# A change to a kernel

A Trainium2 kernel in Tile. Each change is traced through the code before it is run; then its result is given, and at the end why.

## The inputs

From the reference program:

~~~python
kernel_name = 'mk_gnn_ffn_d1_gnn_r8_0d09bc'
_drawn_inputs = setup_inputs
def setup_inputs(seed: int=0):
    np.random.seed(seed)
    _w = jnp.asarray
    def _rec_inputs():
        import jax
        import jax.numpy as jnp
        _gk = jax.random.key(seed)
        x = -0.000125 + 0.9999 * jax.random.normal(jax.random.fold_in(_gk, 1), (8192, 512), jnp.float32)
        src = jax.random.randint(jax.random.fold_in(_gk, 2), (131072,), 0, 8192, jnp.int32)
        dst = jax.random.randint(jax.random.fold_in(_gk, 3), (131072,), 0, 8192, jnp.int32)
        _o = jnp.argsort(dst, stable=True)
        src = src[_o]
        dst = dst[_o]
        edge_weight = jax.random.uniform(jax.random.fold_in(_gk, 12), (131072,), jnp.float32, 0.0, 0.999998)
        return (x, src, dst, edge_weight)
    x, src, dst, edge_weight = _rec_inputs()
    def _L0_gnn_setup():
        import jax, jax.numpy as jnp
        import numpy as np
        N_NODES = 8192
        N_EDGES = 65536
        FEAT_DIM = 512
        EMBED_DIM = 512
        key = jax.random.key(seed)
        k1, k2, k3, k4, k5 = jax.random.split(key, 5)
        x = jax.random.normal(k1, (N_NODES, FEAT_DIM), dtype=jnp.float32)
        limit = float(np.sqrt(6.0 / (EMBED_DIM + FEAT_DIM)))
        weight = jax.random.uniform(k2, (EMBED_DIM, FEAT_DIM), dtype=jnp.float32, minval=-limit, maxval=limit)
        row = jax.random.randint(k3, (N_EDGES,), 0, N_NODES, dtype=jnp.int64)
        col = jax.random.randint(k4, (N_EDGES,), 0, N_NODES, dtype=jnp.int64)
        vals = jax.random.uniform(k5, (N_EDGES,), dtype=jnp.float32)
        return {'x': x, 'weight': weight, 'row': row, 'col': col, 'vals': vals}
    _L0_gnn_all = _L0_gnn_setup()
    _L0_gnn_in = {k: v for k, v in _L0_gnn_all.items() if k in ('weight',)}
    del _L0_gnn_all
    def _L0_ffn_setup():
        import jax, jax.numpy as jnp
        import numpy as np
        MARK_AX = 0
        OP_MUL = 1
        OPCODE_BASE = 2
        ALU_LO, ALU_HI = (64, 80)
        AX_CARRY_LO, AX_CARRY_HI = (96, 112)
        OUTPUT_LO, OUTPUT_HI = (128, 144)
        NIB_A, NIB_B, RESULT, OP_START = (0, 1, 2, 3)
        GE_DIM = 160
        N_POS = 8
        N_LAYERS = 7
        OPCODE = 27
        def _decode_nibble(x16):
            return jnp.argmax(x16 > 0.5, axis=-1).astype(x16.dtype)
        key = jax.random.key(seed)
        k1, k2, k3 = jax.random.split(key, 3)
        x_bd = jax.random.uniform(k1, (4, 1024, 512), dtype=jnp.float32)
        W = jax.random.normal(k2, (N_LAYERS, GE_DIM, GE_DIM), dtype=jnp.float32) * 0.05
        b = jax.random.normal(k3, (N_LAYERS, GE_DIM), dtype=jnp.float32) * 0.01
        return {'x_bd': x_bd, 'W': W, 'b': b}
    _L0_ffn_all = _L0_ffn_setup()
    _L0_ffn_in = {k: v for k, v in _L0_ffn_all.items() if k in ('W', 'b')}
    del _L0_ffn_all
    return {'x': x, 'src': src, 'dst': dst, 'edge_weight': edge_weight, 'L0_gnn_weight': _L0_gnn_in['weight'], 'L0_ffn_W': _L0_ffn_in['W'], 'L0_ffn_b': _L0_ffn_in['b']}
def setup_inputs(seed=0):
    import zlib
    import numpy as np
    out = dict(_drawn_inputs(seed))
    spreads = {}
    factors = {}
    for name, (base, spread) in spreads.items():
        noise = np.random.default_rng([zlib.crc32(name.encode()), seed]).standard_normal(out[name].shape)
        drawn = base * np.exp(spread * noise) if base else spread * noise
        out[name] = jnp.asarray(drawn.astype(out[name].dtype))
    for name, factor in factors.items():
        out[name] = (out[name] * factor).astype(out[name].dtype)
    return out
~~~

## The kernel

This version passes the check below. Parts that the changes do not touch are left out, as marked.

~~~python
from contextlib import ExitStack
import concourse.bass as bass
import concourse.tile as tile
from concourse import mybir
from concourse.masks import make_identity
from concourse._compat import with_exitstack
F32 = mybir.dt.float32
BF16 = mybir.dt.bfloat16
I32 = mybir.dt.int32
I16 = mybir.dt.int16
AF = mybir.ActivationFunctionType
OP = mybir.AluOpType
AX = mybir.AxisListType
PSUM = bass.MemoryType.PSUM
DRAM = bass.MemoryType.DRAM
PE, DVE, ACT = mybir.EngineType.PE, mybir.EngineType.DVE, mybir.EngineType.Activation
EPS = 1e-5
ROUND = float(1 << 23)
MARK_AX, OP_MUL = 0, 1
OPVAL = 2 + 27
NIBBLES = 64
OUTPUT = 128
RESULT = 2
GE_IN = (0, 1, 3 + 27)
NPOS = 2
@with_exitstack
def tile_gnn_ffn(
    ctx: ExitStack,
    tc: tile.TileContext,
    x: bass.AP,
    src: bass.AP,
    dst: bass.AP,
    edge_weight: bass.AP,
    gnn_wT: bass.AP,
    ffn_wT: bass.AP,
    ffn_bT: bass.AP,
    out: bass.AP,
):
    nc = tc.nc
    P = 128
    N, D = x.shape
    E = src.shape[0]
    NB = N // P
    EC = E // P
    KD = D // P
    L, GE, _ = ffn_wT.shape
    GB = GE - P
    G = 4
    U, NG, SLOTS = 8, 4, 32
    GC, GQ, CAP, SUB = 8, 8, 40, 2
    GR = EC // GC
    NQ = GR // GQ
    CG = GC * GQ
    HALF = CAP // 2
    LOWS, DSTS, BITS = 8, 13, 10
    LOW = LOWS + DSTS
    FT = EC // NB + 1
    QA, CARRY = 7, 128
    TILES = (6, FT - 6)
    KEEPS = tuple(n * P // 2 for n in TILES)
    ROWS = (QA * GQ * HALF, CARRY + (NQ - QA) * GQ * HALF)
    NEEDS = (KEEPS[0] + CARRY, KEEPS[1])
    GS = 4
    STEP, SLOW, SHARE = 3, 4, 0.5
    assert E % P == 0 and D == 512 and NB == 64 and N <= 1 << DSTS and LOW + BITS <= 31
    assert N % (P * U) == 0 and GB * NG == P and all(NB * n % GS == 0 for n in TILES)
    ctx.enter_context(nc.allow_non_contiguous_dma(reason="small constants"))
    const = ctx.enter_context(tc.tile_pool(name="const", bufs=1))
    dram = ctx.enter_context(tc.tile_pool(name="dram", bufs=1, space=DRAM))
    h_rows = dram.tile([N, D], F32, name="h_rows")
    x1_rows = dram.tile([N, D], F32, name="x1_rows")
    def rows_of(ap, b, n):
        return ap[b * P : (b + n) * P, :].rearrange("(b p) d -> p b d", p=P)
    ident = const.tile([P, P], F32, name="ident")
    make_identity(nc, ident)
    ones = const.tile([P, P], F32, name="ones")
    nc.gpsimd.memset(ones, 1.0)
    eps = const.tile([P, 1], F32, name="eps")
    nc.gpsimd.memset(eps, EPS)
    lanes = const.tile([P, P], F32, name="lanes")
    nc.gpsimd.iota(lanes, pattern=[[1, P]], base=0, channel_multiplier=0,
                   allow_small_or_imprecise_dtypes=True)
    before = const.tile([P, P], F32, name="before")
    nc.gpsimd.iota(before, pattern=[[1, P]], base=0, channel_multiplier=-1,
                   allow_small_or_imprecise_dtypes=True)
    nc.vector.tensor_scalar(before, before, 0.0, None, op0=OP.is_gt)
    rev = const.tile([P, U, 64], F32, name="rev")
    nc.gpsimd.iota(rev, pattern=[[0, U * 4], [-1, 16]], base=16, channel_multiplier=0,
                   allow_small_or_imprecise_dtypes=True)
    steps = const.tile([P, U * NPOS, 16], F32, name="steps")
    nc.gpsimd.iota(steps, pattern=[[0, U * NPOS], [1, 16]], base=0, channel_multiplier=0,
                   allow_small_or_imprecise_dtypes=True)
    misfit = const.tile([1, 1], F32, name="misfit")
    flags = const.tile([1, 2], I32, name="flags")
    slots = const.tile([P, 2, U // 2, SLOTS], F32, name="slots")
    nc.gpsimd.iota(slots, pattern=[[0, U], [1, SLOTS]], base=0, channel_multiplier=0,
                   allow_small_or_imprecise_dtypes=True)
    vts = []
    for i in range(2):
        vt = const.tile([P, U * NPOS, GB], F32, name=f"vt{i}")
        nc.gpsimd.memset(vt, 0.0)
        vts.append(vt)
    at_dst = [const.tile([P, n], I32, name=f"at_dst{i}") for i, n in enumerate(KEEPS)]
    at_row = [const.tile([P, n], F32, name=f"at_row{i}") for i, n in enumerate(KEEPS)]
    at_w = [const.tile([P, n], F32, name=f"at_w{i}") for i, n in enumerate(KEEPS)]
    v_all = const.tile([P, NB * NPOS, 3], F32, name="v_all")
    over = const.tile([P, NB], F32, name="over")
    cols_all = const.tile([P, NB, 16 * NPOS], F32, name="cols_all")
    mine = const.tile([P, U // 2], F32, name="mine")
# ... lines 110 to 112 left out
    w_z = const.tile([P, L - 1, NG, P], F32, name="w_z")
    nc.gpsimd.memset(w_z, 0.0)
    AHEAD = 7
    pass_ctx = ExitStack()
    gp = pass_ctx.enter_context(tc.tile_pool(name="gp", bufs=6))
    mp = pass_ctx.enter_context(tc.tile_pool(name="mp", bufs=AHEAD + 2))
    ps_g = pass_ctx.enter_context(tc.tile_pool(name="ps_g", bufs=3, space=PSUM))
    ps_j = pass_ctx.enter_context(tc.tile_pool(name="ps_j", bufs=1, space=PSUM))
    main_ctx = ExitStack()
    xp1 = main_ctx.enter_context(tc.tile_pool(name="xp1", bufs=2))
    gw = xp1.tile([P, KD, D], F32, name="xg")
    nc.scalar.dma_start(gw, gnn_wT.rearrange("(k p) e -> p k e", p=P))
    w_a = const.tile([P, L, GE], F32, name="w_a")
    w_b = const.tile([P, L, GE], F32, name="w_b")
    w_in = const.tile([P, 1, GE], F32, name="w_in")
    wo_a = const.tile([P, 1, GB], F32, name="wo_a")
    wo_b = const.tile([P, 1, GB], F32, name="wo_b")
    b_a = const.tile([P, L], F32, name="b_a")
    b_b = const.tile([P, L], F32, name="b_b")
    b_out = const.tile([P, 1], F32, name="b_out")
    nc.gpsimd.memset(wo_a, 0.0)
    nc.gpsimd.memset(wo_b, 0.0)
    def rstd_of(pool, var_ap, n, name):
        r = pool.tile([P, n], F32, name=name)
        nc.scalar.activation(r, var_ap, AF.Sqrt, bias=eps)
        nc.vector.reciprocal(r, r)
        return r
    sort_ctx = ExitStack()
    ec = sort_ctx.enter_context(tc.tile_pool(name="ec", bufs=1))
    cells_a = ec.tile([P, max(ROWS)], F32, name="cells_a")
    cells_w = ec.tile([P, max(ROWS)], F32, name="cells_w")
    blk = ec.tile([P, NQ, GC, GQ], BF16, name="blk")
    val_a = ec.tile([P, NQ, GC, GQ], F32, name="val_a")
    val_w = ec.tile([P, NQ, GC, GQ], F32, name="val_w")
    each = ec.tile([P, NB, GQ], BF16, name="each")
    nc.gpsimd.iota(each, pattern=[[1, NB], [0, GQ]], base=0, channel_multiplier=0,
                   allow_small_or_imprecise_dtypes=True)
    lots = ec.tile([P, 2, HALF], BF16, name="lots")
    nc.gpsimd.iota(lots, pattern=[[1, 2], [2, HALF]], base=0, channel_multiplier=0,
                   allow_small_or_imprecise_dtypes=True)
    par = ec.tile([P, CG], F32, name="par")
    nc.gpsimd.iota(par.rearrange("p (a b) -> p a b", b=2), pattern=[[0, CG // 2], [1, 2]],
                   base=0, channel_multiplier=0, allow_small_or_imprecise_dtypes=True)
    above = ec.tile([P, P], BF16, name="above")
    nc.vector.tensor_copy(above, before)
    eye = ec.tile([P, P], BF16, name="eye")
    nc.vector.tensor_copy(eye, ident)
    nil = ec.tile([P, GQ * CAP], BF16, name="nil")
    nc.gpsimd.memset(nil, 0.0)
    found = ec.tile([1, 8], F32, name="found")
    good = ec.tile([1, 8], F32, name="good")
# ... lines 164 to 172 left out
    def spread_weights():
        nc.scalar.copy(wo_a[:, 0, 0:1], w_a[:, L - 1, RESULT : RESULT + 1])
        nc.scalar.copy(wo_b[:, 0, 0:1], w_b[:, L - 1, RESULT : RESULT + 1])
        for g in range(NG):
            gs = slice(GB * g, GB * (g + 1))
            nc.scalar.copy(w_z[gs, 1:, g, :], w_b[gs, 1 : L - 1, 0:P])
            nc.scalar.copy(w_z[GB * g : GB * g + 3, 0, g, :], w_in[GB * g : GB * g + 3, 0, 0:P])
    with tc.tile_pool(name="ld", bufs=1) as ld:
        src_i = ld.tile([P, EC], I32, name="src_i")
        dst_i = ld.tile([P, EC], I32, name="dst_i")
        w_f = ld.tile([P, EC], F32, name="w_f")
        low = ld.tile([P, EC], I32, name="low")
        nc.sync.dma_start(src_i, src.rearrange("(p t) -> p t", p=P))
        nc.sync.dma_start(dst_i, dst.rearrange("(p t) -> p t", p=P))
        nc.sync.dma_start(w_f, edge_weight.rearrange("(p t) -> p t", p=P))
        def by_chunk(ap):
            return ap.rearrange("p (c q g) -> p q c g", c=GC, q=NQ)
# ... lines 190 to 196 left out
        nc.vector.tensor_copy(val_w, by_chunk(w_f))
    def cut(n, parts):
        return [slice(n * i // parts, n * (i + 1) // parts) for i in range(parts)]
    def chunk(ck, ps_c, q, col, parts):
        hot = ck.tile([P, GC, NB, GQ], BF16, name="hot")
        for cs in cut(GC, parts):
            n = cs.stop - cs.start
            nc.vector.tensor_tensor(
# ... lines 205 to 208 left out
        p_base = ps_c.tile([P, NB, GQ], F32, name="p_base")
        for c in range(GC):
            nc.tensor.matmul(p_base, above, hot[:, c], start=(c == 0), stop=(c == GC - 1))
        cum = ck.tile([P, GC, NB, GQ], BF16, name="cum")
        nc.scalar.copy(cum[:, 0], p_base)
        yield STEP, 0
        for c in range(1, GC):
            nc.vector.tensor_tensor(cum[:, c], cum[:, c - 1], hot[:, c - 1], OP.add)
        for cs in cut(GC, parts):
            nc.vector.tensor_tensor(cum[:, cs], cum[:, cs], hot[:, cs], OP.mult)
        yield STEP, 2
        p_rank = ps_c.tile([P, GC, NB // GC, GQ], F32, name="p_rank")
# ... lines 221 to 225 left out
        rank = ck.tile([P, GC, GQ], F32, name="rank")
        nc.vector.tensor_reduce(rank, p_rank.rearrange("p c b g -> p c g b"), AX.X, OP.add)
        slot = ck.tile([P, CG, 1], BF16, name="slot")
        nc.vector.tensor_tensor(slot[:, :, 0], rank.rearrange("p c g -> p (c g)"), par, OP.add)
        at = ck.tile([P, CG, 2, HALF], BF16, name="at")
        ready = {}
        def prepare(c0):
# ... lines 233 to 235 left out
            n0 = c0 * GQ
            for cs in cut(n, max(1, parts * SUB // GC)):
                cs = slice(n0 + cs.start, n0 + cs.stop)
                m = cs.stop - cs.start
# ... lines 240 to 243 left out
            blocks = ck.tile([P, SUB, GQ, NB], F32, name="blocks", bufs=2)
            nc.scalar.copy(blocks, hot[:, c0 : c0 + SUB].rearrange("p c b g -> p c g b"))
            put = ck.tile([P, n, 2, 2, HALF], F32, name="put", bufs=2)
            for i, val in enumerate((val_a, val_w)):
                for cs in cut(SUB, min(parts, SUB)):
                    m = (cs.stop - cs.start) * GQ
                    v = val[:, q, c0 + cs.start : c0 + cs.stop, :].rearrange(
# ... lines 251 to 258 left out
        p_c = ps_c.tile([P, GQ, 2, HALF], F32, name="p_c")
# ... lines 260 to 262 left out
        for c0 in range(0, GC, SUB):
            blocks, put = ready.pop(c0)
            for k in range(SUB * GQ):
                c, g = divmod(k, GQ)
                last = c0 + SUB == GC and k == SUB * GQ - 1
                for h in range(2):
                    nc.tensor.matmul(p_c[h * NB : (h + 1) * NB, g], blocks[:, c, g, :], put[:, k, h],
                                     start=False, stop=last)
            prepare(c0 + 2 * SUB)
            if c0 + SUB < GC:
# ... lines 273 to 276 left out
    def squeeze(part, sq, ps_q, parts):
        ROW, KEEP, NEED = ROWS[part], KEEPS[part], NEEDS[part]
        word = sq.tile([P, ROW], I32, name="word", bufs=2)
        free = sq.tile([P, ROW], F32, name="w2", bufs=2)
        dist = sq.tile([P, ROW], F32, name="w2", bufs=2)
        far = sq.tile([P, ROW], I32, name="go")
        nc.vector.tensor_scalar(free, cells_a[:, :ROW], 0.0, None, op0=OP.is_equal)
        for cs in cut(ROW, parts):
            nc.vector.tensor_tensor_scan(
                dist[:, cs], free[:, cs], free[:, cs],
                dist[:, cs.start - 1 : cs.start] if cs.start else 0.0, op0=OP.add, op1=OP.max)
        empty = sq.tile([P, 2], F32, name="empty")
# ... lines 289 to 295 left out
        p_n = ps_q.tile([1, 2, P], F32, name="p_n", bufs=1)
        for i in range(2):
            nc.tensor.matmul(p_n[:, i, :], empty[:, i : i + 1], ident, start=True, stop=True)
        nc.vector.tensor_scalar(free, free, -1.0, 1.0, op0=OP.mult, op1=OP.add)
        for cs in cut(ROW, parts):
            nc.vector.tensor_tensor(dist[:, cs], dist[:, cs], free[:, cs], OP.mult)
        nc.vector.tensor_copy(word, cells_a[:, :ROW])
        yield SLOW, SHARE
        nc.vector.tensor_copy(far, dist)
        for cs in cut(ROW, parts):
            nc.vector.scalar_tensor_tensor(word[:, cs], far[:, cs], LOW, word[:, cs],
                                           op0=OP.logical_shift_left, op1=OP.bitwise_or)
# ... lines 308 to 325 left out
        for bit in range(LOW, LOW + BITS):
# ... lines 327 to 329 left out
            go = sq.tile([P, ROW], I32, name="go")
            nc.vector.tensor_scalar(go[:, : m + s], word[:, : m + s], 31 - bit, 31,
                                    op0=OP.logical_shift_left, op1=OP.arith_shift_right)
            stay = sq.tile([P, ROW], I32, name="word", bufs=2)
            w2 = sq.tile([P, ROW], F32, name="w2", bufs=2)
            nc.scalar.copy(w2[:, :n], wt[:, :n])
            for cs in cut(n, parts):
                nc.vector.scalar_tensor_tensor(stay[:, cs], go[:, cs], -1, word[:, cs],
                                               op0=OP.bitwise_xor, op1=OP.bitwise_and)
            yield SLOW, SHARE
            for to, of in ((stay, word), (w2, wt)):
                for cs in cut(m, parts):
                    ds = slice(cs.start + s, cs.stop + s)
                    nc.vector.copy_predicated(to[:, cs], go[:, ds], of[:, ds])
            word, wt = stay, w2
            yield SLOW, SHARE
        FULL, REST = divmod(KEEP, P)
        WIDE = KEEP + REST
        fld = sq.tile([P, max(ROWS)], I32, name="go")[:, :NEED]
        row_f = sq.tile([P, WIDE], F32, name="row_f")
        dst_f = sq.tile([P, WIDE], F32, name="dst_f")
        w_c = sq.tile([P, WIDE], F32, name="w_c")
# ... lines 352 to 355 left out
        nc.vector.tensor_scalar(row_f[:, :KEEP], fld[:, :KEEP], -1.0, None, op0=OP.add)
        fld = sq.tile([P, max(ROWS)], I32, name="go")[:, :NEED]
        nc.vector.tensor_scalar(fld[:, :KEEP], word[:, :KEEP], LOWS, (1 << DSTS) - 1,
                                op0=OP.logical_shift_right, op1=OP.bitwise_and)
        nc.vector.tensor_copy(dst_f[:, :KEEP], fld[:, :KEEP])
        if REST:
            for f in (row_f, dst_f, w_c):
                nc.vector.tensor_copy(f[:, KEEP:], f[:, KEEP - REST : KEEP])
        if part == 0:
            nc.vector.tensor_scalar(fld[:, KEEP:], word[:, KEEP:NEED], (1 << LOW) - 1, None,
                                    op0=OP.bitwise_and)
            nc.vector.tensor_copy(cells_a[:, :CARRY], fld[:, KEEP:])
            nc.vector.tensor_copy(cells_w[:, :CARRY], wt[:, KEEP:NEED])
        yield SLOW, SHARE
        for f, to in ((dst_f, at_dst[part]), (row_f, at_row[part]), (w_c, at_w[part])):
            for k0 in range(0, WIDE // P, 4):
                ks = range(k0, min(k0 + 4, WIDE // P))
                p_f = ps_q.tile([P, 4, P], F32, name="p_f")
                for k in ks:
                    nc.tensor.transpose(p_f[:, k - k0, :], f[:, k * P : (k + 1) * P], ident)
                n = min(FULL, k0 + 4) - k0
                nc.scalar.copy(to[:, k0 * P : (k0 + n) * P],
                               p_f[:, :n].rearrange("p k b -> p (k b)"))
                if FULL in ks:
                    for h in range(2):
                        hs = slice(h * NB, (h + 1) * NB)
                        nc.scalar.copy(to[hs, FULL * P :], p_f[hs, FULL - k0, hs])
            yield SLOW, SHARE
    def order(part):
        qs, col, fine = (range(QA), 0, 1) if part == 0 else (range(QA, NQ), CARRY, GC)
        with tc.tile_pool(name="ck", bufs=1) as ck, \
                tc.tile_pool(name="ps_c", bufs=1, space=PSUM) as ps_c:
            for q in qs:
                yield from chunk(ck, ps_c, q, col, fine)
                col += GQ * HALF
        with tc.tile_pool(name="sq", bufs=1) as sq, \
                tc.tile_pool(name="ps_q", bufs=2, space=PSUM) as ps_q:
            yield from squeeze(part, sq, ps_q, fine)
    def project():
        pairs, parts = {}, {}
        def load(b0):
            if b0 < NB:
                t = gp.tile([P, GS, D], F32, name="g")
                nc.sync.dma_start(t[:, 0:2], rows_of(x, b0, 2))
                pairs[b0] = t
        def scale(b0):
            t = pairs[b0]
            mv = mp.tile([P, 2, 2], F32, name="mv_h", bufs=2)
            for j in range(2):
                st = mp.tile([P, 6], F32, name="st_h", bufs=2)
                nc.vector.bn_stats(st, t[:, j])
                nc.vector.bn_aggr(mv[:, j, :], st)
            rstd = rstd_of(mp, mv[:, :, 1], 2, "rstd_h")
            nmr = mp.tile([P, 2], F32, name="nmr_h", bufs=2)
            nc.vector.scalar_tensor_tensor(nmr, mv[:, :, 0], -1.0, rstd, op0=OP.mult, op1=OP.mult)
            for j in range(2):
                nc.scalar.activation(t[:, 2 + j], t[:, j], AF.Identity, bias=nmr[:, j : j + 1],
                                     scale=rstd[:, j : j + 1])
        def turn(b):
            t = pairs[b - b % 2]
            if b % 2 == 0:
                parts[b] = gp.tile([P, GS, D], F32, name="g")
            p_t = ps_g.tile([P, D], F32, name="p_g")
            for k in range(KD):
                nc.tensor.transpose(p_t[:, k * P : (k + 1) * P],
                                    t[:, 2 + b % 2, k * P : (k + 1) * P], ident)
            nc.scalar.copy(parts[b - b % 2][:, b % 2], p_t)
        load(0)
        load(2)
        scale(0)
        turn(0)
        for b in range(NB):
            if b % 2 == 0 and b + 2 < NB:
                scale(b + 2)
            if b + 1 < NB:
                turn(b + 1)
            if b % 2 == 1:
                load(b + 3)
            t = parts[b - b % 2]
            p_h = ps_g.tile([P, D], F32, name="p_g")
            for k in range(KD):
                nc.tensor.matmul(p_h, t[:, b % 2, k * P : (k + 1) * P], gw[:, k, :],
                                 start=(k == 0), stop=(k == KD - 1))
            nc.scalar.copy(t[:, 2 + b % 2], p_h)
            if b % 2:
                nc.sync.dma_start(rows_of(h_rows, b - 1, 2), t[:, 2:4])
                del pairs[b - 1], parts[b - 1]
            yield
    NBUF = [NB * n // GS for n in TILES]
    hots = {}
    p_j = ps_j.tile([1, 2, GS], F32, name="p_j")
    def places(n):
        part, n = (0, n) if n < NBUF[0] else (1, n - NBUF[0])
        at = []
        for t in range(n * GS, (n + 1) * GS):
            b, k = divmod(t, TILES[part])
            at.append(k // 2 * P + k % 2 * NB + b)
        return part, at
    def rows_for(n):
        g = gp.tile([P, GS, D], F32, name="g")
        part, at = places(n)
        for k, i in enumerate(at):
            nc.gpsimd.indirect_dma_start(
                out=g[:, k, :], out_offset=None, in_=h_rows,
                in_offset=bass.IndirectOffsetOnAxis(ap=at_dst[part][:, i : i + 1], axis=0))
        return g
    def hots_for(n):
        if n >= sum(NBUF):
            return
        hot = mp.tile([P, GS, P], F32, name="hot")
        part, at = places(n)
        for k, i in enumerate(at):
            nc.vector.tensor_scalar(hot[:, k, :], lanes, at_row[part][:, i : i + 1],
                                    at_w[part][:, i : i + 1], op0=OP.is_equal, op1=OP.mult)
        hots[n] = hot
    man_ctx = ExitStack()
    man_ctx.enter_context(tc.manual_schedule(engines={PE, DVE, ACT}))
    first, second, heads = order(0), order(1), project()
    LEAD = 2
    due, early = LEAD, 0
    for b, _ in enumerate(heads):
        while first and due <= b + 1:
            step = next(first, None)
            if step is None:
                first = None
            else:
                due += step[1]
        if first is None and early < AHEAD:
            hots_for(early)
            early += 1
    assert first is None
    for n in range(early, AHEAD):
        hots_for(n)
    spread_weights()
    quads = [slice(GB * g, GB * (g + 1)) for g in range(NG)]
    def layers(fp, ps_a, ps_s, v, T):
        ha = hb = None
        for i in range(L - 1):
            p_b = ps_s.tile([P, T], F32, name="p_b")
            p_a = ps_a.tile([P, NG, T], F32, name="p_a")
            last_hb, last_ha = hb, ha
            hb = fp.tile([P, T], F32, name="hb")
            ha = fp.tile([P, NG, T], F32, name="ha")
            def evict_b():
                nc.vector.tensor_scalar(hb, p_b, b_b[:, i : i + 1], 0.0, op0=OP.add, op1=OP.max)
            def evict_a():
                nc.scalar.activation(ha, p_a, AF.Relu, bias=b_a[:, i : i + 1])
            if i == 0:
                for g in range(NG):
                    r = slice(GB * g, GB * g + 3)
                    nc.tensor.matmul(p_b[quads[g], :], w_in[r, 0, P:GE], v[r, :], start=True,
                                     stop=True)
                evict_b()
                for g in range(NG):
                    nc.tensor.matmul(p_a[:, g, :], w_z[:, 0, g, :], v, start=True, stop=True)
                evict_a()
                yield
                continue
            for g in range(NG):
                nc.tensor.matmul(p_b[quads[g], :], w_b[quads[g], i, P:GE], last_hb[quads[g], :],
                                 start=True, stop=False)
            for g in range(NG):
                nc.tensor.matmul(p_b[quads[g], :], w_a[:, i, P:GE], last_ha[:, g, :],
                                 start=False, stop=True)
            evict_b()
            fa, fh = p_a.rearrange("p g t -> p (g t)"), last_ha.rearrange("p g t -> p (g t)")
            for c in range(0, NG * T, 512):
                cs = slice(c, min(c + 512, NG * T))
                nc.tensor.matmul(fa[:, cs], w_a[:, i, 0:P], fh[:, cs], start=True, stop=False)
            for g in range(NG):
                nc.tensor.matmul(p_a[:, g, :], w_z[:, i, g, :], last_hb, start=False,
                                 stop=((g + 1) * T % 512 == 0 or g == NG - 1))
            evict_a()
            yield
        p_r = ps_s.tile([P, T], F32, name="p_b")
        for g in range(NG):
            nc.tensor.matmul(p_r[quads[g], :], wo_b[quads[g], 0, :], hb[quads[g], :],
                             start=True, stop=False)
        for g in range(NG):
            nc.tensor.matmul(p_r[quads[g], :], wo_a[:, 0, :], ha[:, g, :], start=False, stop=True)
        rr = fp.tile([P, T], F32, name="rr", bufs=1)
        nc.vector.tensor_copy(rr, p_r)
        yield rr
    def one_hot(fp, p_t, rows, n):
        res = fp.tile([P, n, 1], F32, name="res")[:rows]
        nc.vector.tensor_scalar(res[:, :, 0], p_t, b_out[:rows], 0.0, op0=OP.add, op1=OP.max)
        nc.vector.tensor_scalar(res, res, 15.0, ROUND, op0=OP.min, op1=OP.add)
        nc.vector.tensor_scalar(res, res, -ROUND, None, op0=OP.add)
        add = fp.tile([P, n, 16], F32, name="add", bufs=1)[:rows]
        nc.vector.tensor_tensor(add, steps[:rows, :n, :], res.to_broadcast([rows, n, 16]),
                                OP.is_equal)
        return add
    def ffn(fp, ps_a, ps_s, u, b0, n, xu, mv, early=False):
        us, Q = slice(b0, b0 + n), n // 2
        T = Q * SLOTS
        rstd = rstd_of(fp, mv[:, :, 1], n, "rstd_f")
        nmr = fp.tile([P, n], F32, name="nmr_f")
        nc.vector.scalar_tensor_tensor(nmr, mv[:, :, 0], -1.0, rstd, op0=OP.mult, op1=OP.mult)
        up = fp.tile([P, n], F32, name="up_f")
        nc.vector.tensor_scalar(up, rstd, 1.0, None, op0=OP.add)
        yield
        ln = fp.tile([P, n, P], F32, name="ln", bufs=1)
# ... lines 558 to 562 left out
        both = fp.tile([P, n], F32, name="both")
        mask = fp.tile([P, n], F32, name="mask")
        slot = fp.tile([P, n], F32, name="slot")
        nc.vector.tensor_tensor(both, ln[:, :, MARK_AX], ln[:, :, OP_MUL], OP.min)
        nc.vector.tensor_scalar(mask, both, 0.5, None, op0=OP.is_ge)
        p_k = ps_s.tile([P, n], F32, name="p_v")
        nc.tensor.matmul(p_k, before, mask, start=True, stop=True)
        hit = fp.tile([P, n, 64], F32, name="hit", bufs=1)
        nib = fp.tile([P, 2, n, NPOS], F32, name="nib", bufs=1)
        rest = fp.tile([P, 2, n, NPOS], F32, name="rest", bufs=1)
# ... lines 573 to 591 left out
        pick = fp.tile([P, 2, Q, SLOTS], F32, name="pick")
# ... lines 593 to 596 left out
        p_v = ps_s.tile([P, Q, SLOTS], F32, name="p_v")
# ... lines 598 to 602 left out
        v = fp.tile([P, T], F32, name="v", bufs=1)
        nc.vector.tensor_copy(v, p_v.rearrange("p q s -> p (q s)"))
        yield
        p_k = ps_s.tile([P, 2, P], F32, name="p_v")
        for h in range(2):
            nc.tensor.transpose(p_k[:T, h, :], pick[:, h].rearrange("p q s -> p (q s)"), ident)
        back = fp.tile([P, 2, P], F32, name="back")
        nc.scalar.copy(back[:T], p_k[:T])
        left = list(range(n))
        def settle(k):
            for j in left[:k]:
                nc.scalar.activation(xu[:, j, :], xu[:, j, :], AF.Identity,
                                     bias=nmr[:, j : j + 1], scale=up[:, j : j + 1])
            del left[:k]
        end = OUTPUT + 16 * NPOS
        rr = None
        for rr in layers(fp, ps_a, ps_s, v, T):
            if rr is None:
                if left:
                    settle(n // 4)
                    if early and not left:
                        nc.sync.dma_start(rows_of(out, b0, n)[:, :, end:], xu[:, :, end:])
                yield
        assert not left
        yield
        p_t = ps_s.tile([P, NG, GB], F32, name="p_v")
        nc.tensor.transpose(p_t[:T].rearrange("p g f -> p (g f)"), rr, ident)
        add = one_hot(fp, p_t[:T, :, 0], T, NG)
        apart = fp.tile([P, 2, Q, 16 * NPOS], F32, name="apart", bufs=1)
# ... lines 632 to 638 left out
        p_o = ps_s.tile([P, 2, Q, 16 * NPOS], F32, name="p_v")
# ... lines 640 to 643 left out
        colq = cols.rearrange("p (q h) c -> p h q c", h=2)
        for h in range(2):
            nc.vector.scalar_tensor_tensor(colq[:, h], p_o[:, h], 2.0, colq[:, h], op0=OP.mult,
                                           op1=OP.add)
        if early:
            nc.sync.dma_start(rows_of(out, b0, n)[:, :, :end], xu[:, :, :end])
        else:
            nc.sync.dma_start(rows_of(out, b0, n), xu)
        nc.vector.tensor_copy(cols_all[:, us, :], cols)
        yield
    def again():
        T = U // 2 * P
        with tc.tile_pool(name="fa", bufs=1) as fa, tc.tile_pool(
            name="ps_fa", bufs=1, space=PSUM
        ) as ps_a, tc.tile_pool(name="ps_fs", bufs=1, space=PSUM) as ps_s:
            for u in range(NB // U):
                us = slice(u * U, (u + 1) * U)
                vt = vts[u % 2]
                nc.vector.tensor_copy(vt[:, :, 0:3],
                                      v_all[:, u * U * NPOS : (u + 1) * U * NPOS, :])
                vk = vt.rearrange("p (k g) f -> p k (g f)", g=NG)
                p_v = ps_s.tile([P, NG, P], F32, name="p_v")
                for k in range(NG):
                    nc.tensor.transpose(p_v[:, k, :], vk[:, k, :], ident)
                v = fa.tile([P, T], F32, name="v")
                nc.vector.tensor_copy(v, p_v)
                rr = None
                for rr in layers(fa, ps_a, ps_s, v, T):
                    pass
                p_t = ps_s.tile([P, NG, P], F32, name="p_v")
                for k in range(NG):
                    nc.tensor.transpose(p_t[:, k, :], rr[:, k * P : (k + 1) * P], ident)
                add = one_hot(fa, p_t.rearrange("p k (g f) -> p (k g) f", g=NG)[:, :, 0], P, U * NPOS)
                addv = add.rearrange("p (j s) i -> p j (s i)", s=NPOS)
                nc.vector.tensor_tensor(
                    addv, addv, over[:, us].rearrange("p (j o) -> p j o", o=1).to_broadcast(
                        [P, U, 16 * NPOS]), OP.mult)
                cols = cols_all[:, us, :]
                nc.vector.scalar_tensor_tensor(cols, addv, 2.0, cols, op0=OP.mult, op1=OP.add)
                nc.sync.dma_start(rows_of(out, u * U, U)[:, :, OUTPUT : OUTPUT + 16 * NPOS], cols)
    def fetch(gp, dst_ap, row_ap, w_ap):
        g = gp.tile([P, D], F32, name="g1")
        nc.gpsimd.indirect_dma_start(
            out=g, out_offset=None, in_=h_rows,
            in_offset=bass.IndirectOffsetOnAxis(ap=dst_ap, axis=0))
        hot = gp.tile([P, P], F32, name="hot1")
        nc.vector.tensor_scalar(hot, lanes, row_ap, w_ap, op0=OP.is_equal, op1=OP.mult)
        return hot, g
    def stats(fp, xj, mvj):
        st6 = fp.tile([P, 6], F32, name="st6")
        nc.vector.bn_stats(st6, xj)
        nc.vector.bn_aggr(mvj, st6)
    def blocks_of(part):
        for b in range(NB):
            p_g = ps_g.tile([P, D], F32, name="p_g")
            for k in range(TILES[part]):
                m, i = divmod(b * TILES[part] + k, GS)
                if i == 0:
                    n = m + part * NBUF[0]
                    hots_for(n + AHEAD)
                    hot, g = hots.pop(n), rows_for(n)
                    nc.tensor.matmul(p_j[:, part, :], hot[:, GS - 1, :].bitcast(BF16)[:, 1:2],
                                     g.rearrange("p k d -> p (k d)").bitcast(BF16).rearrange(
                                         "p (k d) -> p k d", k=GS)[:, :, 1],
                                     start=(m == 0), stop=(m == NBUF[part] - 1))
                nc.tensor.matmul(p_g, hot[:, i, :], g[:, i, :], start=(k == 0),
                                 stop=(k == TILES[part] - 1))
                yield b, k, p_g
    def begin():
        AFTER = 2
        late_at, due = (NBUF[0] - AHEAD) * GS - 1, 0
        def load(b0):
            t = xp1.tile([P, G, D], F32, name="xg")
            nc.sync.dma_start(t, rows_of(x, b0, G))
            return t
        def add(b, p_g):
            xg = xs[b // G]
            nc.vector.tensor_add(xg[:, b % G, :], xg[:, b % G, :], p_g)
            if b % 2:
                h = b % G
                nc.sync.dma_start(rows_of(x1_rows, b - 1, 2), xg[:, h - 1 : h + 1, :])
        xs, last = {0: load(0)}, None
        for b, k, p_g in blocks_of(0):
            t = b * TILES[0] + k
            if k == AFTER and b % G == 0 and b + G < NB:
                xs[b // G + 1] = load(b + G)
            if k == AFTER and last:
                add(*last)
            if k == TILES[0] - 1:
                last = (b, p_g)
            if t == due:
                due += next(second, (NB * FT,))[0]
            if t == late_at:
                for _ in second:
                    pass
        return lambda: add(*last)
    def evenly():
        AFTER = 3
        units = [(b, U) for b in range(0, NB - U, U)] + [(NB - U, U // 2), (NB - U // 2, U // 2)]
        unit_of = {b0 + j: (u, j) for u, (b0, n) in enumerate(units) for j in range(n)}
        with tc.tile_pool(name="xp", bufs=3) as xp, tc.tile_pool(name="fp", bufs=2) as fp, \
                tc.tile_pool(name="ps_a", bufs=1, space=PSUM) as ps_a, \
                tc.tile_pool(name="ps_s", bufs=1, space=PSUM) as ps_s:
            def load(u):
                if u < len(units):
                    b0, n = units[u]
                    xus[u] = xp.tile([P, n, D], F32, name="xu")
                    mvs[u] = fp.tile([P, n, 2], F32, name="mv_f")
                    for j in range(0, n, G):
                        nc.sync.dma_start(xus[u][:, j : j + G, :], rows_of(x1_rows, b0 + j, G))
            def block(b, p_g):
                u, j = unit_of[b]
                xj = xus[u][:, j, :]
                nc.vector.tensor_add(xj, xj, p_g)
                stats(fp, xj, mvs[u][:, j, :])
                if j == units[u][1] - 1:
                    works.append(ffn(fp, ps_a, ps_s, u, *units[u], xus.pop(u), mvs.pop(u),
                                     early=(u == len(units) - 1)))
            def step():
                if works and next(works[0], works) is works:
                    works.pop(0)
            xus, mvs, works, last = {}, {}, [], None
            load(0)
            for b, k, p_g in blocks_of(1):
                u, j = unit_of[b]
                if k == AFTER:
                    if j == 0:
                        load(u + 1)
                    if last:
                        block(*last)
                if k == TILES[1] - 1:
                    last = (b, p_g)
                every = 5 if units[u][1] == U else 2
                if (j * TILES[1] + k) % every == every - 1:
                    step()
            block(*last)
            while works:
                step()
    rest = begin()
    sort_ctx.close()
    rest()
    main_ctx.close()
    def anyhow():
        REC, NCH, AHEAD, LOADED = 3, 4, 1, 8
        CW = EC // NCH
        MT = EC + NB
        recs = dram.tile([P * MT, REC], I32, name="recs")
        rec_rows = recs.rearrange("(p t) r -> p (t r)", p=P)
        offs = const.tile([1, MT], I32, name="offs")
        with tc.tile_pool(name="gs", bufs=1) as gs, tc.tile_pool(name="rk", bufs=3) as rk, \
                tc.tile_pool(name="ps_sort", bufs=1, space=PSUM) as ps_sort:
            rec = gs.tile([P, EC, REC], I32, name="rec")
            blk = gs.tile([P, EC], BF16, name="blk_g")
            pos = gs.tile([P, EC], F32, name="pos")
            base = gs.tile([P, NB], F32, name="base")
            zeros = gs.tile([P, max(CW, NB)], BF16, name="zeros")
            src_i = gs.tile([P, EC], I32, name="src_g")
            dst_i = gs.tile([P, EC], I32, name="dst_g")
            w_f = gs.tile([P, EC], F32, name="w_g")
            nc.sync.dma_start(src_i, src.rearrange("(p t) -> p t", p=P))
            nc.sync.dma_start(dst_i, dst.rearrange("(p t) -> p t", p=P))
            nc.sync.dma_start(w_f, edge_weight.rearrange("(p t) -> p t", p=P))
            zrow = gs.tile([P, 1, MT // 4], I32, name="zrow")
            nc.gpsimd.memset(zrow, 0)
            nc.scalar.dma_start(rec_rows.rearrange("p (q k) -> p q k", q=4 * REC),
                                zrow.to_broadcast([P, 4 * REC, MT // 4]))
            nc.gpsimd.memset(zeros, 0.0)
            nc.gpsimd.memset(pos, 0.0)
            nc.vector.tensor_scalar(rec[:, :, 0], src_i, 7, None, op0=OP.logical_shift_right)
            nc.vector.tensor_copy(blk, rec[:, :, 0])
            nc.vector.tensor_scalar(src_i, src_i, P - 1, None, op0=OP.bitwise_and)
            nc.gpsimd.tensor_copy(rec[:, :, 0].bitcast(F32), src_i)
            nc.gpsimd.tensor_copy(rec[:, :, 1], w_f.bitcast(I32))
            nc.gpsimd.tensor_copy(rec[:, :, 2], dst_i)
            cnt = gs.tile([P, NB], F32, name="cnt")
            same = gs.tile([P, EC], BF16, name="same")
# ... lines 820 to 822 left out
            p_pre = ps_sort.tile([P, 2, NB], F32, name="p_pre")
            nc.tensor.matmul(p_pre[:, 0, :], before, cnt, start=True, stop=True)
            nc.tensor.matmul(p_pre[:, 1, :], ones, cnt, start=True, stop=True)
            nt_i = gs.tile([P, NB], I32, name="nt_i")
            nt = gs.tile([P, NB], F32, name="nt")
            end = gs.tile([P, NB], F32, name="end")
            first = gs.tile([P, NB], F32, name="first")
# ... lines 830 to 836 left out
            tiles_f = gs.tile([NB, MT], F32, name="tiles_f")
            nc.gpsimd.iota(tiles_f, pattern=[[1, MT]], base=0, channel_multiplier=0,
                           allow_small_or_imprecise_dtypes=True)
            p_end = ps_sort.tile([NB, 1], F32, name="p_end")
            nc.tensor.matmul(p_end, end[0:1, :], ones[0:1, 0:1], start=True, stop=True)
            end_c = gs.tile([NB, 1], F32, name="end_c")
            nc.vector.tensor_copy(end_c, p_end)
            nc.vector.tensor_scalar(tiles_f, tiles_f, end_c, None, op0=OP.is_ge)
            for c in range(0, MT, 512):
                n = min(512, MT - c)
                p_off = ps_sort.tile([1, 512], F32, name="p_off")
# ... lines 848 to 851 left out
            for c in range(NCH):
                cs = slice(c * CW, (c + 1) * CW)
                for b in range(NB):
                    m = rk.tile([P, CW], I16, name="m")
                    nc.vector.tensor_scalar(m, blk[:, cs], float(b), None, op0=OP.is_equal)
                    sc = rk.tile([P, CW], F32, name="sc")
# ... lines 858 to 862 left out
                place = rk.tile([P, CW], I32, name="place", bufs=1)
                lo = rk.tile([P, CW], I32, name="lo", bufs=1)
                at = rk.tile([P, CW], I32, name="at", bufs=2)
# ... lines 866 to 876 left out
        with tc.tile_pool(name="big", bufs=1) as big:
            xa = big.tile([P, NB, D], F32, name="xa")
            xf = xa.rearrange("p b d -> p (b d)")
            for b in range(0, NB, G):
                nc.sync.dma_start(xa[:, b : b + G, :], rows_of(x, b, G))
            with tc.tile_pool(name="st", bufs=2) as st, tc.tile_pool(name="gp", bufs=2) as gp, \
                    tc.tile_pool(name="ps_g", bufs=4, space=PSUM) as ps_g, \
                    tc.manual_schedule(engines={DVE}):
                SW = MT // 8
                sums, parts = {}, {}
                def apart(t):
                    c, t1 = divmod(t, SW)
                    if t1 == 0:
                        parts[c] = st.tile([P, SW, REC], I32, name="srt")
                        nc.sync.dma_start(parts[c].rearrange("p t r -> p (t r)"),
                                          rec_rows[:, c * SW * REC : (c + 1) * SW * REC])
                    srt = parts[c]
                    hot, g = fetch(gp, srt[:, t1, 2:3], srt[:, t1, 0:1].bitcast(F32),
                                   srt[:, t1, 1:2].bitcast(F32))
                    sums[t] = ps_g.tile([P, D], F32, name="p_g")
                    nc.tensor.matmul(sums[t], hot, g, start=True, stop=True)
                for t in range(AHEAD):
                    apart(t)
                for t in range(MT):
                    if t + AHEAD < MT:
                        apart(t + AHEAD)
                    if t % LOADED == 0:
                        _, offsets = nc.values_load_multi_w_load_instructions(
                            offs[0:1, t : t + LOADED], engines=[DVE], min_val=0,
                            max_val=(NB - 1) * D,
                            skip_runtime_bounds_check_because="clamped where they are worked out")
                    o = offsets[t % LOADED]
                    nc.vector.tensor_add(xf[:, bass.ds(o, D)], xf[:, bass.ds(o, D)], sums.pop(t))
            for b in range(0, NB, G):
                nc.sync.dma_start(rows_of(x1_rows, b, G), xa[:, b : b + G, :])
        with tc.tile_pool(name="fp", bufs=1) as fp, tc.tile_pool(
            name="ps_fa", bufs=1, space=PSUM
        ) as ps_a, tc.tile_pool(name="ps_fs", bufs=1, space=PSUM) as ps_s:
            for u in range(NB // U):
                xu = fp.tile([P, U, D], F32, name="xu")
                nc.sync.dma_start(xu, rows_of(x1_rows, u * U, U))
                mv = fp.tile([P, U, 2], F32, name="mv_f")
                for j in range(U):
# ... lines 920 to 922 left out
    evenly()
    man_ctx.close()
    pass_ctx.close()
    with tc.tile_pool(name="ov", bufs=1) as ov, tc.tile_pool(name="ps_o", bufs=1, space=PSUM) as ps_o:
        most = ov.tile([P, 1], F32, name="most")
        nc.vector.tensor_reduce(most, over, AX.X, OP.max)
        p_m = ps_o.tile([1, 1], F32, name="p_m")
# ... lines 930 to 938 left out
def kernel(x, src, dst, edge_weight, L0_gnn_weight, L0_ffn_W, L0_ffn_b):
# ... lines 940 to 953 left out
    for name, a in given.items():
        a = np.ascontiguousarray(a)
        arrays[f"in_{name}_dram"] = a
        args.append(nc.dram_tensor(f"in_{name}_dram", a.shape, mybir.dt.from_np(a.dtype),
                                   kind="ExternalInput").ap())
    o = nc.dram_tensor("out_0_dram", given["x"].shape, F32, kind="ExternalOutput").ap()
# ... lines 960 to 964 left out
~~~

## The check

Each version is built for the chip and then run in the instruction-level simulator with its race detector on. The run must end, and the outputs must be finite and agree with the reference within bounds. A version can fail by a data race, a semaphore race, a deadlock, NaN or inf, wrong values, a read of memory that it has not written, or a refusal by the build. The simulator fills memory that was never written with NaN and refuses most reads of bytes that still belong to an earlier tile. Tile gives a tile its slot at its first write; tiles of one tag take their slots in the order in which the code first writes them, while other ready work may be reordered; a deadlock over slots is found when the kernel is built.

## Change 1, to the kernel above

~~~diff
--- before.py
+++ after.py
@@ -14,6 +14,7 @@
 PSUM = bass.MemoryType.PSUM
 DRAM = bass.MemoryType.DRAM
 PE, DVE, ACT = mybir.EngineType.PE, mybir.EngineType.DVE, mybir.EngineType.Activation
+SP = mybir.EngineType.SP
 EPS = 1e-5
 ROUND = float(1 << 23)
 MARK_AX, OP_MUL = 0, 1
@@ -437,9 +438,10 @@
                 nc.tensor.matmul(p_h, t[:, b % 2, k * P : (k + 1) * P], gw[:, k, :],
                                  start=(k == 0), stop=(k == KD - 1))
             nc.scalar.copy(t[:, 2 + b % 2], p_h)
-            if b % 2:
+            if b >= NB - 2:
+                nc.sync.dma_start(rows_of(h_rows, b, 1), t[:, 2 + b % 2 : 3 + b % 2])
+            elif b % 2:
                 nc.sync.dma_start(rows_of(h_rows, b - 1, 2), t[:, 2:4])
-                del pairs[b - 1], parts[b - 1]
             yield
     NBUF = [NB * n // GS for n in TILES]
     hots = {}
@@ -469,7 +471,7 @@
                                     at_w[part][:, i : i + 1], op0=OP.is_equal, op1=OP.mult)
         hots[n] = hot
     man_ctx = ExitStack()
-    man_ctx.enter_context(tc.manual_schedule(engines={PE, DVE, ACT}))
+    man_ctx.enter_context(tc.manual_schedule(engines={PE, DVE, ACT, SP}))
     first, second, heads = order(0), order(1), project()
     LEAD = 2
     due, early = LEAD, 0
@@ -725,10 +727,10 @@
         xs, last = {0: load(0)}, None
         for b, k, p_g in blocks_of(0):
             t = b * TILES[0] + k
+            if k == AFTER and last:
+                add(*last)
             if k == AFTER and b % G == 0 and b + G < NB:
                 xs[b // G + 1] = load(b + G)
-            if k == AFTER and last:
-                add(*last)
             if k == TILES[0] - 1:
                 last = (b, p_g)
             if t == due:
~~~

### Trace

1. Hunks in order.
   - A name `SP = mybir.EngineType.SP` is added.
   - In `project`, blocks 62 and 63 are each stored to `h_rows` alone, from one plane of their `g` tile. Earlier pairs are stored as before, and `del pairs[b - 1], parts[b - 1]` is gone.
   - `manual_schedule` now also holds SP, so the `nc.sync` DMAs inside it keep code order.
   - In `begin`, `add(*last)` now precedes `load(b + G)`. This touches tag `xg` (two slots) and `x1_rows`.

2. New stores. At b=62, `t[:, 2:3]` is [128,1,512], and `rows_of(h_rows, 62, 1)` gives rows 7936..8063 in the same shape. At b=63, `t[:, 3:4]` goes to rows 8064..8191. Each plane is written just above by `nc.scalar.copy(t[:, 2 + b % 2], p_h)`, so the bytes exist. Odd b up to 61 still take the `elif`, so all 64 blocks are stored once. The gathers read the tile `h_rows`, whose two extra writers are ordinary tracked writes. SBUF to DRAM from SP is a plain HWDGE copy.

3. Does the missing `del` keep slots held? Tile's releases depend on a tile's accessors. The code also shows this: `xs` in `begin` keeps references to all sixteen `xg` tiles while the pool has two slots. The Python reference therefore does not hold the slot.

4. SP order in `project`, tag `g`, six slots. First writes run pairs0, pairs2, parts0, parts2, pairs4, parts4, pairs6.
   - At b=1 `load(4)` is the fifth tile and takes a free slot; the store of parts0 follows it on SP.
   - At b=3 `load(6)` is the seventh. pairs0 was last read by `turn(1)` at b=0 and parts0 was stored at b=1, both earlier in code.
   - A middle trip, b=31: `load(34)` can take pairs28's slot, whose last reader `turn(29)` was at b=28, and parts28's store at b=29 is already ahead.
   - At b=61 and 63 the guard `if b0 < NB` skips the load.

   No SP load waits for a later SP store here.

5. SP order in `begin`, tag `xg`: `gw` holds one slot and `load(0)` takes the other.
   - At b=0, k=2, `last` is None; `load(4)` waits for `gw`, whose last reader is a `project` matmul, earlier on PE.
   - At b=4, k=2, `add(3)` stores blocks 2 and 3, the last access to `xs[0]`; then `load(8)` takes that slot. The former order would have put this load in front of the store it needs, with SP in order; the swap removes that cycle.
   - At b=32, `add(31)` precedes `load(36)`, which needs `xs[6]` (blocks 24..27), already stored.
   - At b=60, `b + G < NB` is false.

   `add` needs only a tile loaded earlier: at b=5 it adds block 4 from `xs[1]`, loaded at b=0.

6. `evenly` was not swapped: `load(u + 1)` at j=0, k=3 precedes `block(*last)`. Pool `xp` has three slots, so `load(3)` in unit 2 needs unit 0's tile, whose last access on SP is the `out` store in `ffn`. Is that store issued earlier? Work 0 is appended in unit 1 at tile 3. With `TILES[1]` = 17 - 6 = 11, unit 1 has 88 tiles, and steps fall at 4, 9, ..., 84, which is 17 of them. The next step is at tile 4 of unit 2, after the load.

7. Printed yields of `ffn`: one after `up`, one after `v`, six from `layers` (L-1 = 6), one after `assert not left`, and one after the store, ten in all. The store runs in the advance that reaches the last yield. Lines left out could hold more; up to seven more still put unit 0's store within 17 advances. For no backlog, the closing advance that pops the work must also fit, so six more are allowed. The partly left out lines of `ffn` cannot settle that count. On the printed yields, 11 advances suffice.

8. The tail. `load(7)` in unit 6 needs unit 4's tile, processed in unit 5. `load(8)` at b=56 needs unit 5's, processed in unit 6. Units 7 and 8 step every second tile and load nothing further. The early store of `out[..., end:]` follows four `settle(1)` calls, and no load stands behind it.

9. From `begin` to `evenly`: `rest()` issues `add(63)` and its store before `load(0)` of `evenly`, so reads of `x1_rows` follow their writes in SP order and carry tracked waits for completion. The Trainium skill's DMA page says DMAs on one queue are not ordered in completion; Tile supplies the semaphore waits from the accesses, and fixing the order removes none of them. Any SP transfers in the hidden lines of `squeeze` cannot be judged.

10. Forecast: no printed fault. The riskiest access is `load(u + 1)` in `evenly`, waiting on an SP store that must be ahead of it; 17 steps against ten printed yields close it, with the hidden yields the remaining doubt, which would appear as a slot deadlock. The swap in `begin` closes the other cycle. A pass is expected.

Verdict before the run: it passes the check (chance of passing: 77 in 100).

### Result

The version passed the check.

## Why change 1 passed

A near version deadlocked:

~~~text
DeadlockException: Deadlock detected!
Tile xg_3478 (needed by I-3479, InstDMACopy from kernel.py::719) is waiting for a slot of tag 'xg' (without tag= or offset=, a tile's tag is its name) of pool 'xp1' (bufs=2); all of that tag's slots are held by xg_3073, xg_3113.
Tile blocks_4018 (needed by I-4019, InstTensorCopy from kernel.py::246) is waiting for a slot of tag 'blocks' (without tag= or offset=, a tile's tag is its name) of pool 'ck' (bufs=2); all of that tag's slots are held by blocks_3961, blocks_3970.
[cut]
~~~

From that version to this one:

~~~diff
--- before.py
+++ after.py
@@ -728,8 +728,8 @@
         for b, k, p_g in blocks_of(0):
             t = b * TILES[0] + k
+            if k == AFTER and last:
+                add(*last)
             if k == AFTER and b % G == 0 and b + G < NB:
                 xs[b // G + 1] = load(b + G)
-            if k == AFTER and last:
-                add(*last)
             if k == TILES[0] - 1:
                 last = (b, p_g)
~~~

The risky edit is putting SP under `manual_schedule`, so `nc.sync` DMAs issue in code order, while `xp1` has two `xg` slots.

In `begin` at b=4, k=2, `load(8)` needs the slot of `xs[0]` (blocks 0 to 3). The last access to that tile is the store in `add`, run by `add(*last)` with block 3. The passing order puts `add(*last)` ahead of `load(b + G)`, so the releasing store is already ahead on SP.

The near version has those two swapped, and its message names tag `xg` of pool `xp1`, bufs=2, held by xg_3073 and xg_3113. The waiter xg_3478 is likely `load(8)` and the holders `xs[0]` and `xs[1]`: `gw` would carry a far earlier id. The load waits for a store queued behind it on SP. The `blocks` wait is likely a consequence: DVE later needs the tile that never loads, and PE and ACT stall behind it.

The rule comes from the code and the message: on an engine kept in code order, a slot's releasing access must precede the write that needs the slot. The kernel before the change had the same load-first order, but SP was outside `manual_schedule`, so the store could go first. Nothing reaches a chip from the near version.

The trace in hindsight. The forecast was right, and step 5 decided it by the actual cause: the swap removes the cycle on `xg`.

One false detail there: "`load(36)`, which needs `xs[6]` (blocks 24..27), already stored". At b=32 the slots hold `xs[7]` and `xs[8]`, so `load(36)` needs `xs[7]`, blocks 28 to 31, whose last store is in the `add(31)` just issued. That makes the swap matter at every group from b=4 to b=56. Step 2 also miscounts: the stores of blocks 62 and 63 replace one pair store, so `h_rows` has one extra writer, not two.

The recounts in steps 4, 6, 7 and 8 hold: six `g` slots, 17 advances, ten printed yields, eleven advances to pop.

Step 7 rested on left-out lines of `ffn`, and step 9 left `squeeze` open; the pass settles that neither deadlocks in this version.

To carry over. When an engine that issues DMAs is added to a manual schedule, check for each tile pool that the store releasing a slot stands in code before the load that needs that slot, counting slots against tiles still awaiting their store.
